# A change to a kernel

A Trainium2 kernel in raw Bass. Each change is traced through the code before it is run; then its result is given, and at the end why.

## The inputs

From the reference program:

~~~python
kernel_name = 'mk_macaron_d1_jaxref_r4_9d2037'
~~~

The reference program's inputs, by name, type and shape:

~~~text
L0_attn_resid: float32 [4, 1024, 256]
L0_attn_norm_w: float32 [256]
L0_attn_skip_w: float32 [512, 256]
L0_attn_in_w: float32 [512, 256]
L0_attn_conv_w: float32 [512, 4]
L0_attn_conv_b: float32 [512]
L0_attn_wd1: float32 [64, 512]
L0_attn_wd2: float32 [512, 64]
L0_attn_wd2_b: float32 [512]
L0_attn_wB: float32 [16, 512]
L0_attn_wC: float32 [16, 512]
L0_attn_A_log: float32 [512, 16]
L0_attn_W_D: float32 [512]
L0_attn_out_w: float32 [256, 512]
L0_ffn_cn_w1: float32 [256, 256]
L0_ffn_cn_b1: float32 [256]
L0_ffn_cn_w2: float32 [256, 128]
L0_ffn_cn_b2: float32 [128]
L0_ffn_cn_w3: float32 [128, 64]
L0_ffn_cn_b3: float32 [64]
L0_ffn_cn_w4: float32 [64, 1]
L0_ffn_cn_b4: float32 [1]
L0_ffn_gc_w1: float32 [256, 128]
L0_ffn_gc_b1: float32 [128]
L0_ffn_gc_w2: float32 [128, 64]
L0_ffn_gc_b2: float32 [64]
L0_ffn_gc_w3: float32 [64, 1]
L0_ffn_gc_b3: float32 [1]
L0_ffn_adaptive_range: float32 [1]
~~~

## The kernel

This version passes the check below. Parts that the changes do not touch are left out, as marked.

~~~python
from contextlib import ExitStack
import concourse.bass as bass
from concourse import mybir
F32 = mybir.dt.float32
BF16 = mybir.dt.bfloat16
ALU = mybir.AluOpType
ACT = mybir.ActivationFunctionType
AX = mybir.AxisListType
P = 128
BATCH, SEQ, DIM = 4, 1024, 256
INNER, STATE, RANK, TAPS = 512, 16, 64, 4
EPS = 1e-5
KD = DIM // P
KE = INNER // P
TILES = BATCH * SEQ // P
BT = SEQ // P
BANK = 512
HALVES = SEQ // BANK
XROWS = RANK + 2 * STATE
H3 = 64
CYCLES = 3
W256 = {"in": (0, INNER), "skip": (INNER, INNER), "w1": (2 * INNER, DIM), "w2": (2 * INNER + DIM, P),
# ... lines 23 to 37 left out
    def __init__(self, engine, sem):
        self.engine, self.sem, self.count = engine, sem, 0
    def __call__(self, instruction):
        self.count += 1
        instruction.then_inc(self.sem, 1)
        self.engine.wait_ge(self.sem, self.count)
def ffn(nc, mem, name, load_sem, store, next_moments):
    STEPS = CYCLES * BATCH
    HEAD, TAIL = -1, STEPS
    x_tok, w256, w128, w64 = mem["x_tok"], mem["w256"], mem["w128"], mem["w64"]
    ident, sign = mem["ident"], mem["sign"]
    def batch(s):
        return s // (2 * CYCLES) * 2 + s % 2
    def cycle(s):
        return s % (2 * CYCLES) // 2
    WORK = [(HEAD, 0, "in", 0, t) for t in range(BT // 2)]
# ... lines 54 to 64 left out
    uses = [w[2:] for w in WORK]
    def due(s, place):
        return [w[2:] for w in WORK if w[:2] == (s, place)]
    def bank_of(kind, b, t):
        return t if (kind, b) in (("in", 0), ("back", 2), ("back", 3)) and (b, t) != (2, 0) else 7
    with ExitStack() as ctx:
        sb = lambda n, s, d=F32: ctx.enter_context(nc.sbuf_tensor(f"{name}_{n}", s, d))
        sem = lambda n: ctx.enter_context(nc.semaphore(f"{name}_{n}"))
        bank = [ctx.enter_context(nc.psum_tensor(f"{name}_bank{i}", [P, BANK], F32)) for i in range(8)]
        stats = sb("stats", [P, TILES, 6])
        moments = sb("moments", [P, TILES, 2])
        scratch = sb("scratch", [P, 1])
        std = sb("std", [P, TILES])
        rstd = sb("rstd", [P, TILES])
        z_tok = sb("z_tok", [P, 4, DIM])
# ... lines 80 to 102 left out
        def w(t, table, key, k=None):
            o, n = table[key]
            return t[:, k, o:o + n] if k is not None else t[:, o:o + n]
        def done_count(use):
            return uses.index(use) + 1
        def wait_read(engine, use):
            before = uses[:uses.index(use) + 1]
            backs = sum(u[0] == "back" for u in before)
            if use[0] == "back":
                engine.wait_ge(back_added, backs)
            else:
                engine.wait_ge(work_read, len(before) - backs)
        def updates(s, h):
            return (s * HALVES + h + 1) * 5
        @block.vector
        def _(dve):
            chain = Chain(dve, base_ready)
            def moments_of(batches):
                for b in batches:
                    if load_sem is not None:
                        dve.wait_ge(load_sem["x"], b + 1)
                    for t in range(b * BT, (b + 1) * BT):
                        last = nc.vector.bn_stats(stats[:, t, :], x_tok[:, t, :])
                last.then_inc(stats_ready, 1)
                dve.wait_ge(stats_ready, stats_count[batches])
                for b in batches:
                    for t in range(b * BT, (b + 1) * BT):
                        last = nc.vector.bn_aggr(moments[:, t, :], stats[:, t, :])
                last.then_inc(moments_ready, 1)
            stats_count = {(0,): 1, (1,): 2, (2, 3): 3}
            def invert(batches):
                ts = slice(batches[0] * BT, (batches[-1] + 1) * BT)
                dve.wait_ge(std_ready, stats_count[batches])
                nc.vector.reciprocal(rstd[:, ts], std[:, ts]).then_inc(rstd_ready, 1)
                dve.wait_ge(rstd_ready, stats_count[batches])
            def normalise(b, t):
                o = b * BT + 2 * t
                if (b, t) >= (0, 2):
                    earlier = (b, t - 2) if t >= 2 else (b - 1, t + 2)
                    dve.wait_ge(work_done, done_count(("in",) + earlier))
                for i in range(2):
                    last = nc.vector.tensor_scalar(z_tok[:, (2 * t + i) % 4, :], x_tok[:, o + i, :],
                                                   moments[:, o + i, 0:1], rstd[:, o + i:o + i + 1],
                                                   ALU.subtract, ALU.mult)
                last.then_inc(z_ready, 1)
            def sum_up(b):
                wait_read(dve, ("in", b, 3))
                nc.vector.tensor_reduce(total[:, :, b:b + 1], state[:, :, b * SEQ:(b + 1) * SEQ].unsqueeze(2),
                                        AX.X, ALU.add).then_inc(total_ready, 1)
            def coupling_base(b):
                wait_read(dve, ("g", b, 2))
                one = slice(b, b + 1)
                chain(nc.vector.tensor_scalar(constant[:, one], gt[:, one], w(w128, W128, "ar"), 0.7, ALU.mult, ALU.mult))
                chain(nc.vector.tensor_scalar(shifted[:, one], constant[:, one], 0.1, None, ALU.add))
                chain(nc.vector.tensor_scalar(base[:, one], shifted[:, one], sign[:, 0:1], None, ALU.mult))
# ... lines 158 to 175 left out
            def add_back(b, t):
                use = ("back", b, t)
                dve.wait_ge(work_done, done_count(use))
                tiles = x_tok[:, b * BT + 2 * t:b * BT + 2 * t + 2, :]
                nc.vector.scalar_tensor_tensor(tiles, bank[bank_of(*use)][:, :].rearrange("p (a d) -> p a d", a=2),
                                               0.5, tiles, ALU.mult, ALU.add).then_inc(back_added, 1)
            last_stats = []
            def measure(b, lo, hi):
                if next_moments is None:
                    return
                dve.wait_ge(back_added, b * 4 + hi)
                for t in range(b * BT + 2 * lo, b * BT + 2 * hi):
                    last = nc.vector.bn_stats(stats[:, t, :], x_tok[:, t, :])
                last_stats[:] = [last]
            def aggregate(last):
                last.then_inc(stats_ready, 1)
                dve.wait_ge(stats_ready, 4)
                for t in range(TILES):
                    nc.vector.bn_aggr(next_moments[:, t, :], stats[:, t, :])
# ... lines 195 to 215 left out
            def adds(s, places):
                for place in places:
                    for kind, b, t in due(s, place):
                        if kind == "back":
                            add_back(b, t)
# ... lines 221 to 251 left out
        def _(pe):
# ... lines 253 to 266 left out
            def layer2(s, h):
                pe.wait_ge(h1_ready, s * 4 + h * 2 + 2)
                if s > 0 and h == 0:
                    pe.wait_ge(th_ready, s * HALVES)
                if s > 0 and h == 1:
                    pe.wait_ge(h2_ready, s * HALVES)
                for k in range(KD):
                    last = nc.tensor.matmul(bank[4 + h][:, :], w(w256, W256, "w2", k),
                                            h1[:, k, h * BANK:(h + 1) * BANK], start=k == 0, stop=k == KD - 1)
                last.then_inc(l2_done, 1)
            def layer3(s):
                pe.wait_ge(h2_ready, s * HALVES + 2)
                if s > 0:
                    pe.wait_ge(th_ready, s * HALVES - 1)
                for h in range(HALVES):
                    last = nc.tensor.matmul(bank[6][h * H3:(h + 1) * H3, :], w(w128, W128, "w3"),
                                            h2[:, h * BANK:(h + 1) * BANK], start=True, stop=True)
                last.then_inc(l3_done, 1)
            def layer4(s):
                pe.wait_ge(h3_ready, s + 1)
                for h in range(HALVES):
                    o = W128["w4"][0]
                    nc.tensor.matmul(bank[6 if h == 0 else 4][:, :], w128[h * H3:(h + 1) * H3, o:o + P],
                                     h3[h * H3:(h + 1) * H3, :], start=True, stop=True).then_inc(l4_done, 1)
            def work(use):
# ... lines 292 to 322 left out
                last.then_inc(work_done, 1)
            def side(s, place):
                for use in due(s, place):
                    work(use)
# ... lines 327 to 352 left out
        def _(act):
            def deviation(batches, count):
                ts = slice(batches[0] * BT, (batches[-1] + 1) * BT)
                act.wait_ge(moments_ready, count)
                nc.scalar.activation(std[:, ts], moments[:, ts, 1], ACT.Sqrt, bias=mem["eps"][:, 0:1])\
                    .then_inc(std_ready, 1)
            def gelu1(s, h, m):
                act.wait_ge(l1_done, s * 4 + h * 2 + m + 1)
                o = W128["b1"][0] + m
                nc.scalar.activation(h1[:, m, h * BANK:(h + 1) * BANK], bank[h * 2 + m][:, :], ACT.Gelu,
                                     bias=w128[:, o:o + 1]).then_inc(h1_ready, 1)
            def gelu2(s, h):
                act.wait_ge(l2_done, s * HALVES + h + 1)
                nc.scalar.activation(h2[:, h * BANK:(h + 1) * BANK], bank[4 + h][:, :], ACT.Gelu,
                                     bias=w(w128, W128, "b2")).then_inc(h2_ready, 1)
            def gelu3(s):
                act.wait_ge(l3_done, s + 1)
                nc.scalar.activation(h3[:, :], bank[6][:, :], ACT.Gelu, bias=w(w128, W128, "b3"))\
                    .then_inc(h3_ready, 1)
            def tanh4(s, h):
                act.wait_ge(l4_done, s * HALVES + h + 1)
                if s > 0:
                    act.wait_ge(updated, updates(s - 1, h))
                nc.scalar.activation(th[:, h * BANK:(h + 1) * BANK], bank[6 if h == 0 else 4][:, :], ACT.Tanh,
                                     bias=half_b4[:, 0:1], scale=0.5).then_inc(th_ready, 1)
            def read(s, place):
                for use in due(s, place):
                    kind, b, t = use
# ... lines 381 to 394 left out
                    else:
                        act.wait_ge(constants, 1)
                        op = nc.scalar.activation(gt[:, one], source[:, 0:1], ACT.Tanh, bias=half_b4[:, 1:2],
                                                  scale=0.5)
                    op.then_inc(work_read, 1)
            deviation((0,), 1)
            read(HEAD, 0)
            deviation((1,), 2)
            if load_sem is not None:
                act.wait_ge(load_sem["weights"], 64)
            for s in range(STEPS):
# ... lines 406 to 425 left out
            tanh4(STEPS - 1, 1)
        if load_sem is not None:
            @block.sync
            def _(sp):
                for b in range(BATCH):
                    sp.wait_ge(load_sem[f"x{b}"], 16)
                    sp.sem_inc(load_sem["x"], 1)
        if store is not None:
            @block.sync
            def _(sp):
                stores = [(b, 0, BT) for b in range(BATCH - 1)] + [(BATCH - 1, 0, BT // 2), (BATCH - 1, BT // 2, BT)]
                for b, lo, hi in stores:
                    wait_read(sp, ("back", b, hi // 2 - 1))
                    ts = slice(b * BT + lo, b * BT + hi)
                    sp.dma_start(store[:, ts, :], x_tok[:, ts, :]).then_inc(stored, 16)
                sp.wait_ge(stored, len(stores) * 16)
def setup(nc, mem, load_sem, ins):
    x_tok = mem["x_tok"]
    with nc.Block() as block:
        @block.sync
        def _(sp):
            for b in range(BATCH):
                sp.dma_start(x_tok[:, b * BT:(b + 1) * BT, :], ins["x"][:, b * BT:(b + 1) * BT, :])\
                    .then_inc(load_sem[f"x{b}"], 16)
        @block.scalar
        def _(act):
            for n in ("w256", "w128", "w64", "w512"):
                act.dma_start(mem[n][...], ins[n]).then_inc(load_sem["weights"], 16)
        @block.vector
        def _(dve):
            nc.vector.memset(mem["eps"][:, :], EPS)
            nc.vector.memset(mem["sign"][0:H3, :], 1.0)
            nc.vector.memset(mem["sign"][H3:P, :], -1.0)
        @block.gpsimd
        def _(pool):
# ... lines 461 to 466 left out
            for a in range(3):
                pool.wait_ge(load_sem["select"], a + 1)
                nc.gpsimd.affine_select(out=mem["select"][:, :, :], in_=mem["select"][:, :, :],
                                        compare_op=ALU.not_equal, fill=1.0, base=-32 * a,
                                        pattern=[[-1, STATE], [0, P]], channel_multiplier=1)\
                    .then_inc(load_sem["select"], 1)
def mamba(nc, mem, b_rows):
    x_tok, w256, w512, w64, w128 = mem["x_tok"], mem["w256"], mem["w512"], mem["w64"], mem["w128"]
    ident, select, eps = mem["ident"], mem["select"], mem["eps"]
    HT = BANK // P
    SEGS = BATCH * HALVES
    N = STATE
    PLAN = [(0, 1, "turn", 0), (0, 2, "turn", 1), (1, 1, "in", 0), (1, 2, "in", 1), (2, 1, "in", 2), (2, 2, "in", 3),
            (3, 1, "out", 0), (4, 1, "out", 1), (6, 1, "xproj", 0), (7, 1, "dt", 0), (7, 2, "dt", 1),
            (8, 1, "dt", 2), (8, 2, "dt", 3), (9, 1, "skip", 0), (10, 1, "skip", 1), (11, 1, "skip", 2),
            (12, 1, "skip", 3)]
    AT = {"conv": (7, 7, 9, 9), "tanh_x": (9, 9, 11, 11), "silu": (9, 9, 11, 11), "split": (15,),
          "abs": (18, 19, 20, 21), "exp": (18, 19, 20, 21), "add1": (19, 20, 21, 22), "corr": (21, 23), "ln": (23, 23), "softplus": (29, 31),
          "gate": (21, 23, 25, 27), "z_add": (3,), "out_add": (5, 6), "log1p": (12, 13), "dx": (15, 16)}
    def due(time, kind):
        return [c for c, t in enumerate(AT[kind]) if t == time]
    class Segment:
        def __init__(self, i, parity, core=True, prep=True, out=True, base=None, first=False):
            self.i, self.h, self.core, self.prep, self.out, self.first = i, parity, core, prep, out, first
            self.p = i + 1
            self.ph = 1 - parity
            kinds = {"turn": prep, "in": prep, "xproj": prep, "dt": prep, "skip": core, "out": out}
            self.plan = [w for w in PLAN if kinds[w[2]]]
            self.base = base
        def place(self, kind, c):
            return self.base + [w[2:] for w in self.plan].index((kind, c))
        def at(self, n, slot):
            return [w[2:] for w in self.plan if w[0] == n and w[1] == slot]
    FULL = len(PLAN)
    prologue = Segment(-1, 1, core=False, out=False, base=0)
    head = Segment(0, 0, out=False, base=len(prologue.plan), first=True)
    after_head = head.base + len(head.plan)
    last = Segment(SEGS - 1, 1, prep=False, base=after_head + FULL * (SEGS - 2))
    tail = Segment(SEGS, 0, core=False, prep=False, base=last.base + len(last.plan))
    def middle(k):
        return [Segment(2 * k + 1 + d, 1 - d, base=after_head + FULL * (2 * k + d)) for d in range(2)]
    def run(engine, segment):
        segment(prologue)
        segment(head)
        with engine.Fori(0, (SEGS - 2) // 2) as k:
            for s in middle(k):
                segment(s)
        segment(last)
        segment(tail)
    with ExitStack() as ctx:
        sb = lambda n, s, d=F32: ctx.enter_context(nc.sbuf_tensor(f"m_{n}", s, d))
        sem = lambda n: ctx.enter_context(nc.semaphore(f"m_{n}"))
        bank = [ctx.enter_context(nc.psum_tensor(f"m_bank{i}", [P, BANK], F32)) for i in range(8)]
        moments = mem["moments"]
        root = sb("root", [P, TILES])
        square = sb("square", [P, TILES])
        rstd = sb("rstd", [P, TILES])
        rrms = sb("rrms", [P, TILES])
        xn = sb("xn", [P, 2, KD, BANK])
        negA = sb("negA", [P, KE, STATE])
        expA = sb("expA", [P, KE, STATE])
        diag_d = sb("diag_d", [P, KE, P])
        one = sb("one", [P, 1])
        conv = sb("conv", [P, KE, TAPS + 1])
        pre = sb("pre", [P, KE, TAPS - 1 + BANK])
        th = sb("th", [P, 2, BANK])
        gate = sb("gate", [P, KE, BANK])
        x = sb("x", [P, 2, KE, BANK])
        proj = sb("proj", [XROWS, BANK])
        parts = sb("parts", [RANK + STATE, 2, BANK], BF16)
        tmp_u = sb("tmp_u", [P, KE, BANK])
        delta = sb("delta", [P, 2, KE, BANK])
        dx = sb("dx", [P, 2, KE, BANK])
        brow = sb("brow", [P, 2, 2, BANK])
        u = sb("u", [P, 2, KE, BANK])
        hid = sb("hid", [P, 2, KE, BANK])
        carry = sb("carry", [P, STATE, KE])
        hc = sb("hc", [P, 2, KE, BANK])
        xn_tok = tmp_u[:, 0:2, :].rearrange("p a (b d) -> p (a b) d", d=DIM)
        z_tok = tmp_u[:, 2:4, :].rearrange("p a (b d) -> p (a b) d", d=DIM)
        acc, th_x = dx, tmp_u
        rest = [dx[0:RANK + STATE, a, 0] for a in range(2)]
        mid = [dx[0:RANK + STATE, a, 1].bitcast(BF16)[:, 0:BANK] for a in range(2)]
        S = {n: sem(n) for n in (
            "negA", "conv_w", "root", "square", "rstd", "z", "xn_tok", "z_added", "work_done",
            "work_free", "history", "taps", "conv", "tanh_x", "x", "gate", "parts", "split", "abs", "e", "u1", "corr",
            "ln", "log1p", "delta", "dx", "b_stored", "b_there", "brow0", "brow1", "u", "a", "scan", "carry", "c_done", "hc",
            "y_part", "diag_d", "y", "out_added", "expA", "zeroed")}
        block = ctx.enter_context(nc.Block())
        def col(key, c, n=1):
            o = W512[key][0]
            return w512[:, c, o:o + n]
        @block.sync
        def _(sp):
            def segment(s):
                def load(i, h, q, fresh=False):
                    if not fresh:
                        sp.wait_ge(S["u"], i * N + 2 * q - 2)
                    sp.dma_start(brow[:, q % 2, :, :],
                                 b_rows[h, 2 * q:2 * q + 2, :].unsqueeze(0).to_broadcast([P, 2, BANK]))\
                        .then_inc(S[f"brow{q % 2}"], 16)
                if s.core:
                    for q in range(2, 7):
                        load(s.i, s.h, q)
                if s.prep:
                    sp.wait_ge(S["work_free"], s.place("xproj", 0) + 1)
                    sp.dma_start(b_rows[s.ph], proj[RANK + STATE:XROWS, :]).then_inc(S["b_stored"], 16)
                if s.core:
                    load(s.i, s.h, 7)
                if s.prep:
                    sp.wait_ge(S["b_stored"], 16 * (s.p + 1))
                    sp.sem_inc(S["b_there"], 1)
                    load(s.p, s.ph, 0, fresh=not s.core)
                    load(s.p, s.ph, 1, fresh=not s.core)
            run(sp, segment)
        @block.scalar
        def _(act):
            o = W512["A_log"][0]
            nc.scalar.activation(expA[:, :, :], w512[:, :, o:o + STATE], ACT.Exp).then_inc(S["expA"], 1)
            act.wait_ge(S["expA"], 1)
            nc.scalar.mul(negA[:, :, :], expA[:, :, :], -1.0).then_inc(S["negA"], 1)
            nc.scalar.activation(root[:, :], moments[:, :, 1], ACT.Sqrt, bias=eps[:, 0:1]).then_inc(S["root"], 1)
            act.wait_ge(S["square"], 2)
            nc.scalar.activation(root[:, :], square[:, :], ACT.Sqrt, bias=eps[:, 0:1]).then_inc(S["root"], 1)
            act.wait_ge(S["negA"], 1)
            def segment(s):
                i, p = s.i, s.p
                def decay(n, c):
                    j = i * N + n
                    if not (s.first and n == 0 and c < 2):
                        act.wait_ge(S["scan"], j * KE + c - 1)
                    nc.scalar.activation(bank[4 + c % 2][:, :], delta[:, s.h, c, :], ACT.Exp,
                                         scale=negA[:, c, n:n + 1]).then_inc(S["a"], 1)
                def evacuate(kind, c):
                    act.wait_ge(S["work_done"], s.place(kind, c) + 1)
                    b = bank[6]
                    if kind == "turn":
                        for k in range(KD):
                            o = W128["norm"][0] + k
                            op = nc.scalar.activation(xn[:, s.ph, k, c * 2 * P:(c + 1) * 2 * P],
                                                      b[:, k * 2 * P:(k + 1) * 2 * P], ACT.Copy,
                                                      scale=w128[:, o:o + 1])
                    elif kind == "in":
                        act.wait_ge(S["history"], p + 1)
                        if s.core and not s.first:
                            act.wait_ge(S["u"], i * N)
                        nc.scalar.activation(pre[:, c, TAPS - 1:TAPS - 1 + BANK], b[:, :], ACT.Copy)
                        op = nc.scalar.activation(acc[:, s.ph, c, :], b[:, :], ACT.Identity,
                                                  scale=conv[:, c, TAPS - 1:TAPS], bias=conv[:, c, TAPS:TAPS + 1])
                    elif kind == "skip":
                        if c == 0 and not s.first:
                            act.wait_ge(S["out_added"], 2 * i)
                        if c >= 2:
                            act.wait_ge(S["gate"], i * KE + c - 1)
                        nc.scalar.activation(th[:, c % 2, :], b[:, :], ACT.Tanh, scale=0.5)
                        op = nc.scalar.activation(gate[:, c, :], b[:, :], ACT.Copy)
                    elif kind == "xproj":
                        if s.core:
                            act.wait_ge(S["b_stored"], 16 * p)
                            act.wait_ge(S["parts"], p)
                        op = nc.scalar.activation(proj[:, :], b[0:XROWS, :], ACT.Copy)
                    elif kind == "dt":
                        op = nc.scalar.activation(delta[:, s.ph, c, :], b[:, :], ACT.Identity, bias=col("dt_b", c))
                    elif kind == "out":
                        act.wait_ge(S["gate"], i * KE)
                        op = nc.scalar.activation(th[:, c, :], b[:, :], ACT.Copy)
                    op.then_inc(S["work_free"], 1)
                def side(time):
                    if not s.prep:
                        return
                    for c in due(time, "tanh_x"):
                        act.wait_ge(S["conv"], p * KE + c + 1)
                        if c == 2:
                            act.wait_ge(S["z_added"], p + 1)
                        nc.scalar.activation(th_x[:, c, :], acc[:, s.ph, c, :], ACT.Tanh).then_inc(S["tanh_x"], 1)
                    for c in due(time, "abs"):
                        act.wait_ge(S["work_free"], s.place("dt", c) + 1)
                        act.wait_ge(S["x"], (p + 1) * KE)
                        act.wait_ge(S["parts"], p + 1)
                        nc.scalar.activation(dx[:, s.ph, c], delta[:, s.ph, c], ACT.Abs).then_inc(S["abs"], 1)
                    for c in due(time, "exp"):
                        act.wait_ge(S["abs"], p * KE + c + 1)
                        nc.scalar.activation(dx[:, s.ph, c], dx[:, s.ph, c], ACT.Exp, scale=-1.0).then_inc(S["e"], 1)
                    for c in due(time, "add1"):
                        act.wait_ge(S["e"], p * KE + c + 1)
                        nc.scalar.activation(tmp_u[:, c], dx[:, s.ph, c], ACT.Identity, bias=one[:, 0:1])\
                            .then_inc(S["u1"], 1)
                    for g in due(time, "ln"):
                        cs = slice(2 * g, 2 * g + 2)
                        act.wait_ge(S["corr"], 2 * p + g + 1)
                        nc.scalar.activation(tmp_u[:, cs], tmp_u[:, cs], ACT.Ln).then_inc(S["ln"], 1)
                for n in range(N + 1):
                    if s.core and n < N:
                        if n == 0:
                            act.wait_ge(S["delta"], 2 * (i + 1))
                        decay(n, 0)
                        decay(n, 1)
                    if s.prep and n == 0:
                        act.wait_ge(S["z"], p + 1)
                        for t in range(HT):
                            op = nc.scalar.activation(xn_tok[:, t, :], z_tok[:, t, :], ACT.Copy,
                                                      scale=rrms[:, bass.ds(p * HT + t, 1)])
                        op.then_inc(S["xn_tok"], 1)
                    for w in s.at(n - 2, 2):
                        evacuate(*w)
                    side(2 * n)
                    if s.core and n < N:
                        decay(n, 2)
                        decay(n, 3)
                    for w in s.at(n - 1, 1):
                        evacuate(*w)
                    side(2 * n + 1)
            run(act, segment)
        @block.gpsimd
        def _(pool):
            def segment(s):
                i, p = s.i, s.p
                for n in range(N + 1):
                    if s.core and n < N:
                        j = i * N + n
                        if n == 0:
                            pool.wait_ge(S["dx"], 2 * (i + 1))
                        if n % 2 == 0:
                            pool.wait_ge(S[f"brow{n // 2 % 2}"], 16 * (i * 4 + n // 4 + 1))
                        if not (s.first and n < 2):
                            pool.wait_ge(S["scan"], (j - 1) * KE)
                        nc.gpsimd.tensor_tensor(
                            u[:, n % 2, :, :], dx[:, s.h, :, :],
                            brow[:, n // 2 % 2, n % 2, :].unsqueeze(1).to_broadcast([P, KE, BANK]),
                            ALU.mult).then_inc(S["u"], 1)
                    if s.prep and due(n, "z_add"):
                        pool.wait_ge(S["z"], p + 1)
                        tiles = x_tok[:, bass.ds(p * HT, HT), :] if not isinstance(p, int) \
                            else x_tok[:, p * HT:(p + 1) * HT, :]
                        nc.gpsimd.tensor_tensor(tiles, tiles, z_tok, ALU.add).then_inc(S["z_added"], 1)
                    for g in due(n, "out_add") if s.out else ():
                        pool.wait_ge(S["work_free"], s.place("out", g) + 1)
                        pool.wait_ge(S["z_added"], i)
                        at = (i - 1) * HT + 2 * g
                        tiles = x_tok[:, bass.ds(at, 2), :] if not isinstance(at, int) else x_tok[:, at:at + 2, :]
                        nc.gpsimd.tensor_tensor(tiles, tiles, th[:, g, :].rearrange("p (a d) -> p a d", d=DIM),
                                                ALU.add).then_inc(S["out_added"], 1)
                    for g in due(n, "log1p") if s.prep else ():
                        cs = slice(2 * g, 2 * g + 2)
                        pool.wait_ge(S["ln"], 2 * p + g + 1)
                        nc.gpsimd.tensor_tensor(dx[:, s.ph, cs], tmp_u[:, cs], dx[:, s.ph, cs],
                                                ALU.subtract).then_inc(S["log1p"], 1)
                    for g in due(n, "dx") if s.prep else ():
                        cs = slice(2 * g, 2 * g + 2)
                        pool.wait_ge(S["delta"], 2 * p + g + 1)
                        nc.gpsimd.tensor_tensor(dx[:, s.ph, cs], delta[:, s.ph, cs], x[:, s.ph, cs],
                                                ALU.mult).then_inc(S["dx"], 1)
            run(pool, segment)
        @block.vector
        def _(dve):
            o = W512["conv"][0]
            nc.vector.tensor_scalar(conv[:, :, :], w512[:, :, o:o + TAPS + 1], 0.5, None, ALU.mult)
            nc.vector.memset(pre[:, :, 0:TAPS - 1], 0.0).then_inc(S["history"], 1)
            nc.vector.memset(one[:, :], 1.0)
            for c in range(KE):
                op = nc.vector.tensor_scalar(diag_d[:, c, :], ident[:, :], col("D", c), None, ALU.mult)
            op.then_inc(S["diag_d"], 1)
            nc.vector.memset(parts[:, :, :], 0.0).then_inc(S["zeroed"], 1)
            dve.wait_ge(S["zeroed"], 1)
            dve.wait_ge(S["root"], 1)
            nc.vector.reciprocal(rstd[:, :], root[:, :]).then_inc(S["rstd"], 1)
            dve.wait_ge(S["rstd"], 1)
            nc.vector.tensor_tensor(square[:, :], rstd[:, :], rstd[:, :], ALU.mult).then_inc(S["square"], 1)
            dve.wait_ge(S["square"], 1)
            nc.vector.tensor_tensor(square[:, :], square[:, :], moments[:, :, 1], ALU.mult).then_inc(S["square"], 1)
            dve.wait_ge(S["root"], 2)
            nc.vector.reciprocal(rrms[:, :], root[:, :]).then_inc(S["rstd"], 1)
            dve.wait_ge(S["rstd"], 2)
            def segment(s):
                i, p = s.i, s.p
                def scan(n, c):
                    j = i * N + n
                    dve.wait_ge(S["a"], j * KE + c + 1)
                    nc.vector.tensor_tensor_scan(
                        hid[:, n % 2, c, :], bank[4 + c % 2][:, :], u[:, n % 2, c, :],
                        0.0 if s.h == 0 else carry[:, n, c:c + 1], ALU.mult, ALU.add).then_inc(S["scan"], 1)
                def weigh(n, pair):
                    j = i * N + n
                    cs = slice(2 * pair, 2 * pair + 2)
                    if pair == 0:
                        dve.wait_ge(S["scan"], (j + 1) * KE)
                        if s.h == 0:
                            nc.vector.tensor_copy(carry[:, n, :], hid[:, n % 2, :, BANK - 1])\
                                .then_inc(S["carry"], 1)
                        dve.wait_ge(S["c_done"], j + 1)
                        if not (s.first and n < 2):
                            dve.wait_ge(S["y_part"], j - 1)
                    nc.vector.tensor_tensor(hc[:, n % 2, cs, :], hid[:, n % 2, cs, :],
                                            bank[7][:, :].unsqueeze(1).to_broadcast([P, 2, BANK]),
                                            ALU.mult).then_inc(S["hc"], 1)
                def finish():
                    dve.wait_ge(S["y_part"], i * N)
                    dve.wait_ge(S["gate"], i * KE)
                    for c in range(KE):
                        nc.vector.scalar_tensor_tensor(gate[:, c, :], bank[c][:, :], 0.5, gate[:, c, :],
                                                       ALU.mult, ALU.mult).then_inc(S["y"], 1)
                def normalise():
                    if s.core:
                        dve.wait_ge(S["log1p"], 2 * p)
                    for t in range(HT):
                        at = p * HT + t
                        op = nc.vector.tensor_scalar(z_tok[:, t, :], x_tok[:, at, :], moments[:, at, 0:1],
                                                     rstd[:, bass.ds(at, 1)], ALU.subtract, ALU.mult)
                    op.then_inc(S["z"], 1)
                def convolve(c):
                    dve.wait_ge(S["work_free"], s.place("in", c) + 1)
                    a = acc[:, s.ph, c, :]
                    for k in range(TAPS - 1):
                        if k > 0:
                            dve.wait_ge(S["taps"], (p * KE + c) * (TAPS - 2) + k)
                        nc.vector.scalar_tensor_tensor(a, pre[:, c, k:k + BANK], conv[:, c, k:k + 1], a,
                                                       ALU.mult, ALU.add)\
                            .then_inc(S["taps" if k < TAPS - 2 else "conv"], 1)
                def keep_history():
                    dve.wait_ge(S["conv"], (p + 1) * KE)
                    if s.ph == 0:
                        nc.vector.tensor_copy(pre[:, :, 0:TAPS - 1], pre[:, :, BANK:BANK + TAPS - 1])\
                            .then_inc(S["history"], 1)
                    else:
                        nc.vector.memset(pre[:, :, 0:TAPS - 1], 0.0).then_inc(S["history"], 1)
                    dve.wait_ge(S["history"], p + 2)
                def silu(c):
                    dve.wait_ge(S["tanh_x"], p * KE + c + 1)
                    nc.vector.scalar_tensor_tensor(x[:, s.ph, c, :], th_x[:, c, :], 1.0, acc[:, s.ph, c, :],
                                                   ALU.add, ALU.mult).then_inc(S["x"], 1)
                def gate_skip(c):
                    dve.wait_ge(S["work_free"], s.place("skip", c) + 1)
                    nc.vector.scalar_tensor_tensor(gate[:, c, :], th[:, c % 2, :], 1.0, gate[:, c, :],
                                                   ALU.add, ALU.mult).then_inc(S["gate"], 1)
                def split_c():
                    R = slice(RANK, RANK + STATE)
                    dve.wait_ge(S["work_free"], s.place("xproj", 0) + 1)
                    links = p * 4
                    nc.vector.tensor_copy(parts[R, s.ph, :], proj[R, :]).then_inc(S["split"], 1)
                    dve.wait_ge(S["split"], links + 1)
                    nc.vector.tensor_tensor(rest[s.ph][R, :], proj[R, :], parts[R, s.ph, :], ALU.subtract)\
                        .then_inc(S["split"], 1)
                    dve.wait_ge(S["split"], links + 2)
                    nc.vector.tensor_copy(mid[s.ph][R, :], rest[s.ph][R, :]).then_inc(S["split"], 1)
                    dve.wait_ge(S["split"], links + 3)
                    nc.vector.tensor_copy(parts[0:STATE, s.ph, :], mid[s.ph][R, :]).then_inc(S["split"], 1)
                    nc.vector.tensor_tensor(parts[32:32 + STATE, s.ph, :], rest[s.ph][R, :], mid[s.ph][R, :], ALU.subtract)\
                        .then_inc(S["parts"], 1)
                def round_off(g):
                    cs = slice(2 * g, 2 * g + 2)
                    dve.wait_ge(S["u1"], p * KE + 2 * g + 2)
                    nc.vector.scalar_tensor_tensor(dx[:, s.ph, cs], tmp_u[:, cs], -1.0, dx[:, s.ph, cs],
                                                   ALU.add, ALU.subtract).then_inc(S["corr"], 1)
                def softplus(g):
                    cs = slice(2 * g, 2 * g + 2)
                    dve.wait_ge(S["log1p"], 2 * p + g + 1)
                    nc.vector.scalar_tensor_tensor(delta[:, s.ph, cs], delta[:, s.ph, cs], 0.0, dx[:, s.ph, cs],
                                                   ALU.max, ALU.add).then_inc(S["delta"], 1)
                if s.prep:
                    normalise()
                def side(time):
                    if s.prep:
                        for c in due(time, "conv"):
                            convolve(c)
                            if c == KE - 1:
                                keep_history()
                        for c in due(time, "silu"):
                            silu(c)
                        if due(time, "split"):
                            split_c()
                        for g in due(time, "corr"):
                            round_off(g)
                        for g in due(time, "softplus"):
                            softplus(g)
                    if s.core:
                        for c in due(time, "gate"):
                            gate_skip(c)
                for n in range(N + 1):
                    if s.core and n < N:
                        j = i * N + n
                        dve.wait_ge(S["u"], j + 1)
                        if n == 0 and s.h == 1:
                            dve.wait_ge(S["carry"], (i + 1) * N // 2 if isinstance(i, int) else (i + 1) * (N // 2))
                        if not (s.first and n < 2):
                            dve.wait_ge(S["hc"], 2 * (j - 1))
                    for pair in range(2):
                        if s.core and n < N:
                            scan(n, 2 * pair)
                            scan(n, 2 * pair + 1)
                        if s.core and n > 0:
                            weigh(n - 1, pair)
                        if n == 0 and s.out and pair == 1:
# ... lines 859 to 862 left out
        def _(pe):
            def segment(s):
                i, p = s.i, s.p
                def work(kind, c):
                    place = s.place(kind, c)
                    if not isinstance(place, int) or place > 0:
                        pe.wait_ge(S["work_free"], place)
                    b = bank[6]
                    if kind == "turn":
                        pe.wait_ge(S["xn_tok"], p + 1)
                        for k in range(KD):
                            for t in range(2):
                                op = nc.tensor.transpose(b[:, (2 * k + t) * P:(2 * k + t + 1) * P],
                                                         xn_tok[:, 2 * c + t, k * P:(k + 1) * P], ident[:, :])
                    elif kind in ("in", "skip"):
                        for k in range(KD):
                            o = W256[kind][0] + c * P
                            op = nc.tensor.matmul(b[:, :], w256[:, k, o:o + P],
                                                  xn[:, s.ph if kind == "in" else s.h, k, :],
                                                  start=k == 0, stop=k == KD - 1)
                    elif kind == "xproj":
                        for k in range(KE):
                            pe.wait_ge(S["x"], p * KE + k + 1)
                            op = nc.tensor.matmul(b[0:XROWS, :], col("xproj", k, XROWS), x[:, s.ph, k, :],
                                                  start=k == 0, stop=k == KE - 1)
                    elif kind == "dt":
                        op = nc.tensor.matmul(b[:, :], w64[:, c * P:(c + 1) * P], proj[0:RANK, :],
                                              start=True, stop=True)
                    elif kind == "out":
                        pe.wait_ge(S["y"], i * KE)
                        for t in range(2):
                            for k in range(KE):
                                at = (2 * c + t) * P
                                op = nc.tensor.matmul(b[:, t * DIM:(t + 1) * DIM], gate[:, k, at:at + P],
                                                      col("out", k, DIM), start=k == 0, stop=k == KE - 1)
                    op.then_inc(S["work_done"], 1)
                if s.first:
                    pe.wait_ge(S["diag_d"], 1)
                for n in range(N + 1):
                    j = i * N + n
                    if s.core and n < N:
                        if n == 0:
                            pe.wait_ge(S["parts"], i + 1)
                        if not (s.first and n == 0):
                            pe.wait_ge(S["hc"], 2 * j)
                        nc.tensor.matmul(bank[7][:, :], select[:, n, :], parts[:, s.h, :],
                                         start=True, stop=True).then_inc(S["c_done"], 1)
                    for w in s.at(n, 1):
                        work(*w)
                    if s.core and n > 0:
                        m = n - 1
                        if m == 0 and not s.first:
                            pe.wait_ge(S["y"], i * KE)
                        if m == 0:
# ... lines 917 to 927 left out
def build(nc, x_in, w256_in, w512_in, w128_in, w64_in, out):
    with ExitStack() as ctx:
        sb = lambda n, s, d=F32: ctx.enter_context(nc.sbuf_tensor(n, s, d))
        mem = {
            "x_tok": sb("x_tok", [P, TILES, DIM]),
# ... lines 933 to 940 left out
            "moments": sb("moments", [P, TILES, 2]),
        }
        load_sem = {n: ctx.enter_context(nc.semaphore(f"load_{n}")) for n in ("x", "x0", "x1", "x2", "x3", "weights", "ident", "select")}
# ... lines 944 to 951 left out
        mamba(nc, mem, nc.dram_tensor("b_rows", [2, STATE, BANK], F32, kind="Internal").ap())
        ffn(nc, mem, "f2", None, out.rearrange("b (t p) d -> p (b t) d", p=P), None)
def kernel(**inputs):
# ... lines 955 to 976 left out
    args = [nc.dram_tensor(n, v.shape, mybir.dt.from_np(v.dtype), kind="ExternalInput").ap()
            for n, v in arrays.items()]
    out = nc.dram_tensor("out", arrays["x_in"].shape, F32, kind="ExternalOutput").ap()
# ... lines 980 to 982 left out
~~~

## The check

Each version is built for the chip and then run in the instruction-level simulator with its race detector on. The run must end, and the outputs must be finite and agree with the reference within bounds. A version can fail by a data race, a semaphore race, a deadlock, NaN or inf, wrong values, a read of memory that it has not written, or a refusal by the build. The simulator fills memory that was never written with NaN and refuses most reads of bytes that still belong to an earlier tile.

## Change 1, to the kernel above

~~~diff
--- before.py
+++ after.py
@@ -480,7 +480,7 @@
             (3, 1, "out", 0), (4, 1, "out", 1), (6, 1, "xproj", 0), (7, 1, "dt", 0), (7, 2, "dt", 1),
             (8, 1, "dt", 2), (8, 2, "dt", 3), (9, 1, "skip", 0), (10, 1, "skip", 1), (11, 1, "skip", 2),
             (12, 1, "skip", 3)]
-    AT = {"conv": (7, 7, 9, 9), "tanh_x": (9, 9, 11, 11), "silu": (9, 9, 11, 11), "split": (15,),
+    AT = {"conv": (7, 7, 9, 9), "tanh_x": (9, 9, 11, 11), "silu": (9, 9, 11, 11), "split": (15, 19), "mid": (17,), "z": (3,),
           "abs": (18, 19, 20, 21), "exp": (18, 19, 20, 21), "add1": (19, 20, 21, 22), "corr": (21, 23), "ln": (23, 23), "softplus": (29, 31),
           "gate": (21, 23, 25, 27), "z_add": (3,), "out_add": (5, 6), "log1p": (12, 13), "dx": (15, 16)}
     def due(time, kind):
@@ -522,6 +522,9 @@
         square = sb("square", [P, TILES])
         rstd = sb("rstd", [P, TILES])
         rrms = sb("rrms", [P, TILES])
+        shift = sb("shift", [P, TILES])
+        scale_n = sb("scale_n", [P, TILES])
+        shift_n = sb("shift_n", [P, TILES])
         xn = sb("xn", [P, 2, KD, BANK])
         negA = sb("negA", [P, KE, STATE])
         expA = sb("expA", [P, KE, STATE])
@@ -549,7 +552,7 @@
         mid = [dx[0:RANK + STATE, a, 1].bitcast(BF16)[:, 0:BANK] for a in range(2)]
         S = {n: sem(n) for n in (
             "negA", "conv_w", "root", "square", "rstd", "z", "xn_tok", "z_added", "work_done",
-            "work_free", "history", "taps", "conv", "tanh_x", "x", "gate", "parts", "split", "abs", "e", "u1", "corr",
+            "work_free", "history", "taps", "conv", "tanh_x", "x", "gate", "parts", "rest", "mid", "abs", "e", "u1", "corr",
             "ln", "log1p", "delta", "dx", "b_stored", "b_there", "brow0", "brow1", "u", "a", "scan", "carry", "c_done", "hc",
             "y_part", "diag_d", "y", "out_added", "expA", "zeroed")}
         block = ctx.enter_context(nc.Block())
@@ -624,6 +627,7 @@
                         if s.core:
                             act.wait_ge(S["b_stored"], 16 * p)
                             act.wait_ge(S["parts"], p)
+                        nc.scalar.activation(parts[RANK:RANK + STATE, s.ph, :], b[RANK:RANK + STATE, :], ACT.Copy)
                         op = nc.scalar.activation(proj[:, :], b[0:XROWS, :], ACT.Copy)
                     elif kind == "dt":
                         op = nc.scalar.activation(delta[:, s.ph, c, :], b[:, :], ACT.Identity, bias=col("dt_b", c))
@@ -631,9 +635,25 @@
                         act.wait_ge(S["gate"], i * KE)
                         op = nc.scalar.activation(th[:, c, :], b[:, :], ACT.Copy)
                     op.then_inc(S["work_free"], 1)
+                def standardise(to, scale, bias, signal):
+                    for t in range(HT):
+                        one_tile = x_tok[:, bass.ds(p * HT + t, 1), :].rearrange("p a d -> p (a d)") \
+                            if not isinstance(p, int) else x_tok[:, p * HT + t, :]
+                        op = nc.scalar.activation(to[:, t, :], one_tile, ACT.Identity,
+                                                  scale=scale[:, bass.ds(p * HT + t, 1)],
+                                                  bias=bias[:, bass.ds(p * HT + t, 1)])
+                    op.then_inc(S[signal], 1)
                 def side(time):
                     if not s.prep:
                         return
+                    if due(time, "z"):
+                        standardise(z_tok, rstd, shift, "z")
+                    if due(time, "mid"):
+                        R = slice(RANK, RANK + STATE)
+                        act.wait_ge(S["rest"], p + 1)
+                        nc.scalar.activation(mid[s.ph][R, :], rest[s.ph][R, :], ACT.Copy)
+                        nc.scalar.activation(parts[0:STATE, s.ph, :], rest[s.ph][R, :], ACT.Copy)\
+                            .then_inc(S["mid"], 1)
                     for c in due(time, "tanh_x"):
                         act.wait_ge(S["conv"], p * KE + c + 1)
                         if c == 2:
@@ -662,11 +682,11 @@
                         decay(n, 0)
                         decay(n, 1)
                     if s.prep and n == 0:
-                        act.wait_ge(S["z"], p + 1)
-                        for t in range(HT):
-                            op = nc.scalar.activation(xn_tok[:, t, :], z_tok[:, t, :], ACT.Copy,
-                                                      scale=rrms[:, bass.ds(p * HT + t, 1)])
-                        op.then_inc(S["xn_tok"], 1)
+                        if s.core:
+                            act.wait_ge(S["log1p"], 2 * p)
+                        else:
+                            act.wait_ge(S["rstd"], 5)
+                        standardise(xn_tok, scale_n, shift_n, "xn_tok")
                     for w in s.at(n - 2, 2):
                         evacuate(*w)
                     side(2 * n)
@@ -737,6 +757,11 @@
             dve.wait_ge(S["root"], 2)
             nc.vector.reciprocal(rrms[:, :], root[:, :]).then_inc(S["rstd"], 1)
             dve.wait_ge(S["rstd"], 2)
+            nc.vector.scalar_tensor_tensor(shift[:, :], moments[:, :, 0], -1.0, rstd[:, :], ALU.mult, ALU.mult)\
+                .then_inc(S["rstd"], 1)
+            nc.vector.tensor_tensor(scale_n[:, :], rstd[:, :], rrms[:, :], ALU.mult).then_inc(S["rstd"], 1)
+            dve.wait_ge(S["rstd"], 4)
+            nc.vector.tensor_tensor(shift_n[:, :], shift[:, :], rrms[:, :], ALU.mult).then_inc(S["rstd"], 1)
             def segment(s):
                 i, p = s.i, s.p
                 def scan(n, c):
@@ -765,14 +790,6 @@
                     for c in range(KE):
                         nc.vector.scalar_tensor_tensor(gate[:, c, :], bank[c][:, :], 0.5, gate[:, c, :],
                                                        ALU.mult, ALU.mult).then_inc(S["y"], 1)
-                def normalise():
-                    if s.core:
-                        dve.wait_ge(S["log1p"], 2 * p)
-                    for t in range(HT):
-                        at = p * HT + t
-                        op = nc.vector.tensor_scalar(z_tok[:, t, :], x_tok[:, at, :], moments[:, at, 0:1],
-                                                     rstd[:, bass.ds(at, 1)], ALU.subtract, ALU.mult)
-                    op.then_inc(S["z"], 1)
                 def convolve(c):
                     dve.wait_ge(S["work_free"], s.place("in", c) + 1)
                     a = acc[:, s.ph, c, :]
@@ -798,20 +815,16 @@
                     dve.wait_ge(S["work_free"], s.place("skip", c) + 1)
                     nc.vector.scalar_tensor_tensor(gate[:, c, :], th[:, c % 2, :], 1.0, gate[:, c, :],
                                                    ALU.add, ALU.mult).then_inc(S["gate"], 1)
-                def split_c():
+                def split_c(part):
                     R = slice(RANK, RANK + STATE)
-                    dve.wait_ge(S["work_free"], s.place("xproj", 0) + 1)
-                    links = p * 4
-                    nc.vector.tensor_copy(parts[R, s.ph, :], proj[R, :]).then_inc(S["split"], 1)
-                    dve.wait_ge(S["split"], links + 1)
-                    nc.vector.tensor_tensor(rest[s.ph][R, :], proj[R, :], parts[R, s.ph, :], ALU.subtract)\
-                        .then_inc(S["split"], 1)
-                    dve.wait_ge(S["split"], links + 2)
-                    nc.vector.tensor_copy(mid[s.ph][R, :], rest[s.ph][R, :]).then_inc(S["split"], 1)
-                    dve.wait_ge(S["split"], links + 3)
-                    nc.vector.tensor_copy(parts[0:STATE, s.ph, :], mid[s.ph][R, :]).then_inc(S["split"], 1)
-                    nc.vector.tensor_tensor(parts[32:32 + STATE, s.ph, :], rest[s.ph][R, :], mid[s.ph][R, :], ALU.subtract)\
-                        .then_inc(S["parts"], 1)
+                    if part == 0:
+                        dve.wait_ge(S["work_free"], s.place("xproj", 0) + 1)
+                        nc.vector.tensor_tensor(rest[s.ph][R, :], proj[R, :], parts[R, s.ph, :], ALU.subtract)\
+                            .then_inc(S["rest"], 1)
+                    else:
+                        dve.wait_ge(S["mid"], p + 1)
+                        nc.vector.tensor_tensor(parts[32:32 + STATE, s.ph, :], rest[s.ph][R, :], mid[s.ph][R, :],
+                                                ALU.subtract).then_inc(S["parts"], 1)
                 def round_off(g):
                     cs = slice(2 * g, 2 * g + 2)
                     dve.wait_ge(S["u1"], p * KE + 2 * g + 2)
@@ -822,8 +835,6 @@
                     dve.wait_ge(S["log1p"], 2 * p + g + 1)
                     nc.vector.scalar_tensor_tensor(delta[:, s.ph, cs], delta[:, s.ph, cs], 0.0, dx[:, s.ph, cs],
                                                    ALU.max, ALU.add).then_inc(S["delta"], 1)
-                if s.prep:
-                    normalise()
                 def side(time):
                     if s.prep:
                         for c in due(time, "conv"):
@@ -832,8 +843,8 @@
                                 keep_history()
                         for c in due(time, "silu"):
                             silu(c)
-                        if due(time, "split"):
-                            split_c()
+                        for part in due(time, "split"):
+                            split_c(part)
                         for g in due(time, "corr"):
                             round_off(g)
                         for g in due(time, "softplus"):
~~~

### Trace

1. The diff, in order:
 - `AT`: "split" becomes (15, 19); new "mid" (17,) and "z" (3,).
 - New [P, TILES] SBUF buffers `shift`, `scale_n`, `shift_n`.
 - Semaphore "split" is replaced by "rest" and "mid".
 - ACT xproj evacuation: also writes `parts[64:80, s.ph]` from bank 6.
 - ACT: new `standardise`, and new "z" and "mid" branches in `side`.
 - ACT n == 0: the wait on "z" is replaced by a wait on "log1p" or on "rstd" 5; `xn_tok` is computed straight from `x_tok`.
 - DVE preamble: three more ops on "rstd", counts 3 to 5.
 - DVE: `normalise` and its call are removed; `split_c(part)` has two halves, at times 15 and 19.

2. Space and constants. Three [128, 32] fp32 buffers add 384 bytes per partition, which is small. Do `shift` and its companions exist before they are read? `shift = -mean * rstd` follows `dve.wait_ge(S["rstd"], 2)`. `scale_n` reads `rstd` and `rrms`, both covered by that wait. `shift_n` reads `shift` after `wait_ge(S["rstd"], 4)`. ACT waits for 5 in the prologue. Algebra: x*rstd*rrms - mean*rstd*rrms is the old `xn_tok`. This closes.

3. `standardise` operands: ACT Identity with pointer scale and bias from SBUF. The "in" evacuation already has that form with `conv`. The output `z_tok[:, t, :]` is [P, 256], and the input tile flattens to [P, 256]. The partition starts are all 0.

4. Removed waits. `normalise` held DVE on "log1p" 2*p. DVE's own `softplus(1)` of the preceding preparation waits for 2*(p-1)+2 = 2p, so DVE loses nothing. ACT now waits for 2p itself before it overwrites `tmp_u[:, 0:2]`; for head, p = 1, so the value is 2, which is the prologue's two log1p ops. Of the earlier users of `tmp_u`, add1, round_off and ln precede log1p through "corr" and "ln".

5. `z_tok` at ACT time 3 (n = 1, `side(2 * n + 1)`) writes `tmp_u[:, 2:4]`, already free by the log1p wait. Pool's `z_add` waits for "z" p+1, and `tanh_x` c == 2 waits for "z_added" p+1 before reusing the bytes. Does `x_tok` change between the two standardise calls? Only `z_add` of the same p writes those tiles, and it comes after "z"; `out_add` touches tiles of i-1. This closes.

6. `parts[64:80, s.ph]` from ACT. Among the readers of the slot are PE's select matmuls of segment i-1. ACT waits for `work_done` of xproj in segment i, a later PE instruction, and the Trainium skill's TensorE page states that MATMULs start and complete in program order. The zeroing memset is covered by "rstd" 5, since DVE waited on "zeroed" earlier. ACT is strict FIFO, so work_free on the following `proj` copy covers the `parts` write. The bf16 destination is SBUF, not PSUM. This holds.

7. The split chain: DVE `rest` at 15, ACT `mid` and `parts[0:16]` at 17 behind "rest" p+1, DVE `parts[32:48]` at 19 behind "mid" p+1, raising "parts". The values equal the old ones, since bf16(rest) is what `mid` holds. Who waits for "parts"? PE at n == 0 of the next core segment, xproj evacuation with `parts` p, and ACT "abs": `act.wait_ge(S["parts"], p + 1)`. "abs" c = 0 is due at time 18, and the raise now comes at 19. Can ACT stand at 18 while DVE reaches 19?

8. Prologue (core False, p = 0): there are no decays or scans. ACT does "mid" at 17, then waits at 18 for parts >= 1. DVE reaches part 1 needing only mid >= 1. Its earlier work (conv, silu, part 0) needs only earlier ACT work. It passes.

9. Head (core True, i = 0, p = 1), n = 9. ACT order: `decay(9, 0)`, `decay(9, 1)`, the evacuations of `s.at(7, 2)` (dt 1), then `side(18)`, then `decay(9, 2)`, `decay(9, 3)`. In `side(18)`, abs c = 0 waits for work_free of dt 0 (evacuated at n = 8), for x >= 8, and for parts >= 2.
 DVE order at n = 9: pair 0 has `scan(9, 0)`, `scan(9, 1)`, `weigh(8, 0)`; pair 1 has `scan(9, 2)`, `scan(9, 3)`, `weigh(8, 1)`. `scan(9, 2)` waits for a >= 9*4+3 = 39. ACT has made only 38 when it reaches `side(18)`; the 39th is `decay(9, 2)`, behind the abs wait.

10. Where does DVE call `side(19)`? The call is in the four omitted lines after the pair loop's `finish` condition. The printed part puts scans and weighs first in each pair, and the two halves per n match ACT's `side(2n)` and `side(2n+1)`. With time 2n+pair, or with a call after the loop, time 19 lies behind `scan(9, 2)`. Only an offset numbering on DVE would move it ahead. The other schedule entries fit the plain numbering: corr g = 0 at 21 needs add1 c = 1 at ACT 20, and ln g = 1 at 23 needs corr at DVE 23, where ACT has already issued its decays of n = 11. Before the change the parts raise was at 15, ahead of 18.

11. So the cycle is: ACT abs needs parts 2; DVE part 1 needs `scan(9, 2)`; that needs a 39; that needs ACT to pass abs. No other engine raises "parts" or "a". The values are fixed, so no schedule avoids it.

12. Weighing: the constants, the `tmp_u` reuse and the `parts` hand-off are ordered. The one fault is the "parts" wait at ACT time 18 against its raise at DVE time 19, met in the head segment on every schedule. The forecast is a deadlock, with the unseen position of the DVE `side` call as the remaining doubt.

Verdict before the run: it deadlocks (chance of passing: 8 in 100).

### Result

The version deadlocked.

~~~text
DeadlockException: Deadlock detected!
simulate(): machine quiescent with 50 timeline(s) still parked — deadlock:
  core 0 I-1515: parked on SemWait { wait: SyncWait { sync_type: semaphore, id: 160, ant_name: Some("m_u"), wait_mode: sem_ge_imm, wait_value: Some(12), wait_reg: None }, receive_overhead_ns: 0 }
  core 0 I-1864: parked on SemWait { wait: SyncWait { sync_type: semaphore, id: 145, ant_name: Some("m_parts"), wait_mode: sem_ge_imm, wait_value: Some(2), wait_reg: None }, receive_overhead_ns: 8 }
  core 0 I-3238: parked on SemWait { wait: SyncWait { sync_type: semaphore, id: 162, ant_name: Some("m_scan"), wait_mode: sem_ge_imm, wait_value: Some(40), wait_reg: None }, receive_overhead_ns: 35 }
  core 0 I-3925: parked on SemWait { wait: SyncWait { sync_type: semaphore, id: 161, ant_name: Some("m_a"), wait_mode: sem_ge_imm, wait_value: Some(39), wait_reg: None }, receive_overhead_ns: 7 }
[cut]
~~~

## Trying a fix

Steps 9 to 11 found this cycle: m_parts 2 is ACT's abs wait, m_a 39 is scan(9, 2) on DVE. Pool's m_scan 40 and SP's m_u 12 follow; the message is cut. The raise must precede time 18. Time 17 keeps both hand-offs and the guard over dx.

~~~diff
--- before.py
+++ after.py
@@ -481,5 +481,5 @@
             (8, 1, "dt", 2), (8, 2, "dt", 3), (9, 1, "skip", 0), (10, 1, "skip", 1), (11, 1, "skip", 2),
             (12, 1, "skip", 3)]
-    AT = {"conv": (7, 7, 9, 9), "tanh_x": (9, 9, 11, 11), "silu": (9, 9, 11, 11), "split": (15, 19), "mid": (17,), "z": (3,),
+    AT = {"conv": (7, 7, 9, 9), "tanh_x": (9, 9, 11, 11), "silu": (9, 9, 11, 11), "split": (15, 17), "mid": (17,), "z": (3,),
           "abs": (18, 19, 20, 21), "exp": (18, 19, 20, 21), "add1": (19, 20, 21, 22), "corr": (21, 23), "ln": (23, 23), "softplus": (29, 31),
           "gate": (21, 23, 25, 27), "z_add": (3,), "out_add": (5, 6), "log1p": (12, 13), "dx": (15, 16)}
~~~

DVE part 1 needs only scans and weighs up to n = 8 and "mid". ACT issues decay(8, 3) before `side(17)`, and "rest" comes from DVE time 15, so neither engine waits on later work of the other. No count or buffer changes. The dynamic loop after head was not reached, so a race or value fault there could still show, and the DVE `side` call is in left-out lines. The ordering traced makes a pass likely. Chance of passing: 88 in 100.

The patched version passed the check.

The pass bears out `"split": (15, 17)`: the cycle is gone, and the segments after the head end clean; the patched version was not run on a chip. It cures the fault and gives up the two time steps between ACT's "mid" and DVE part 1. "The raise must precede time 18" is too strict: DVE time 18 likely needs only the 38 decays that ACT has issued by then. That rests on the left-out `side` call.

## Why change 1 failed

The deciding rule is in the code: on an in-order queue, a wait may not stand ahead of work on that queue which the wait's raiser needs first. Before the change DVE ran the whole split at time 15 and raised "parts" there, while ACT first waited for it in `abs` at 18, so the raise needed no decay behind that wait.

The engines' in-order queues and semaphores close this cycle on a chip as well, so it would hang there; not run.

The trace in hindsight. Steps 9 and 11 decided it, and they hold. Step 10 rested on left-out lines, the DVE call of `side`. The result settles its doubt, since DVE parked at `scan(9, 2)` before it had raised "parts". With part 1 at time 17 the patched version passed, as the plain numbering of times predicts.

To carry over. When a change moves a semaphore's raise later in a hand-timed two-engine schedule, compare its time with every wait on it, and check what the raising engine must first get from the engine that waits.
